# A change to a kernel

A Trainium2 kernel in raw Bass. Each change is traced through the code before it is run; then its result is given, and at the end why.

## The inputs

The reference program's inputs, by name, type and shape:

~~~text
L0_attn_a_x: float32 [8, 512, 128]
L0_attn_a_qkv_w: float32 [384, 128]
L0_attn_a_qkv_b: float32 [384]
L0_attn_a_proj_w: float32 [128, 128]
L0_attn_a_proj_b: float32 [128]
L0_attn_b_Wq: float32 [16, 128, 64]
L0_attn_b_Wk: float32 [16, 128, 64]
L0_attn_b_Wv: float32 [16, 128, 64]
L0_attn_b_Wo: float32 [16, 64, 128]
L0_attn_b_bq: float32 [16, 64]
L0_attn_b_bk: float32 [16, 64]
L0_attn_b_bv: float32 [16, 64]
L0_attn_b_bo: float32 [128]
L0_ffn_ln_gamma: float32 [128]
L0_ffn_ln_beta: float32 [128]
L0_ffn_fc1_q: int32 [128, 512]
L0_ffn_fc1_scales: float32 [1, 512]
L0_ffn_fc1_bias: float32 [512]
L0_ffn_fc2_q: int32 [512, 128]
L0_ffn_fc2_scales: float32 [4, 128]
L0_ffn_fc2_bias: float32 [128]
~~~

## The kernel

This version passes the check below. Parts that the changes do not touch are left out, as marked.

~~~python
from contextlib import ExitStack
import numpy as np
import concourse.bass as bass
from concourse import mybir
F32 = mybir.dt.float32
F32R = mybir.dt.float32r
BF16 = mybir.dt.bfloat16
I32 = mybir.dt.int32
ALU = mybir.AluOpType
ACT = mybir.ActivationFunctionType
AX = mybir.AxisListType
P = 128
D = 128
B, N = 8, 512
TT = N // P
BANK = 512
EPS = 1e-5
HA, DA = 16, 8
GH = 4
NG = HA // GH
HB, DB = 16, 64
NP = HB // 2
FF = 512
# ... lines 24 to 29 left out
def wait(eng, sem, v):
    if fits(v):
        eng.wait_ge(sem, v)
def waits(eng, met, *pairs):
    for _, n in pairs:
        if not isinstance(n, int):
            eng.compute_val(n)
    eng.wait_ge(*met)
    for sem, n in pairs:
        wait(eng, sem, n)
def mean_and_variance(nc, dve, stats_done, n, x_of_tile, stats, mv, consts):
    for t in range(TT):
        last = nc.vector.bn_stats(stats[:, t, :], x_of_tile(t))
# ... lines 43 to 45 left out
        last = nc.vector.bn_aggr(mv[:, t, :], stats[:, t, :])
# ... lines 47 to 53 left out
        last = nc.vector.tensor_scalar(out[:, t, :], x_of_tile(t), mv[:, t, 0:1], rstd[:, t:t + 1],
                                       ALU.subtract, ALU.mult)
    return last
def phase_a_inputs(nc, X, IDENT, d, scratch):
    q_d, k_d, v_d = scratch
    with ExitStack() as ctx:
        sb = lambda n, s, t: ctx.enter_context(nc.sbuf_tensor(n, s, t))
        ps = lambda n, s, t: ctx.enter_context(nc.psum_tensor(n, s, t))
        sem = lambda n: ctx.enter_context(nc.semaphore(n))
        W = sb("wa_raw", [P, 5, P], F32)
        WH = sb("wa_hi", [P, 4, P], F32R)
        WL = sb("wa_lo", [P, 4, P], F32R)
        BQK = sb("qk_bias", [P, 4], F32)
        BV = sb("v_bias", [P, P], F32)
# ... lines 68 to 74 left out
        XT = sb("xt", [P, N], F32)
        XTH = sb("xt_hi", [P, N], F32R)
        XTL = sb("xt_lo", [P, N], F32R)
# ... lines 78 to 83 left out
        pT = ps("p_xt", [P, N], F32)
        pQ = ps("p_qk", [P, 4, N], F32)
        pV = ps("p_v", [P, TT, P], F32)
        w_in = sem("a0_w_in")
        x_in = sem("a0_x_in")
        w_split = sem("a0_w_split")
# ... lines 90 to 206 left out
        def _(dve):
# ... lines 208 to 214 left out
            def stage_rest(c, ahead):
# ... lines 216 to 223 left out
                for g in range(NG):
                    src = pV[:, :, g * 32:(g + 1) * 32].rearrange("p t (h d) -> p t h d", h=GH)
                    bias = BV[:, g * 32:(g + 1) * 32].rearrange("p (h d) -> p h d", h=GH)
# ... lines 227 to 248 left out
def phase_a_attention(nc, IDENT, d, scratch, o_d):
    q_d, k_d, v_d = scratch
    SLOTS = B * NG
    with ExitStack() as ctx:
        sb = lambda n, s, t: ctx.enter_context(nc.sbuf_tensor(n, s, t))
        ps = lambda n, s, t: ctx.enter_context(nc.psum_tensor(n, s, t))
        sem = lambda n: ctx.enter_context(nc.semaphore(n))
# ... lines 256 to 260 left out
        NM = [sb(f"neg_max{r}", [P, TT, GH], F32) for r in range(2)]
        NMF = sb("neg_max_rows", [GH, N], F32)
        ZERO = sb("zero", [GH, N], F32)
        NMH = sb("neg_max_hi", [GH, N], F32R)
        NML = sb("neg_max_lo", [GH, N], F32R)
        OT = sb("o_t", [P, N], F32)
        SEL = sb("select_rows", [P, 36], F32)
        RD = sb("recip_den", [P, 4, GH], F32)
        OX = [sb(f"o_rows{r}", [32, GH, 16, DA], F32) for r in range(2)]
        pM = ps("p_max", [P, 2, N], F32)
        pS = [ps(f"p_scores{u}", [P, 2, N], F32) for u in range(2)]
        pO = ps("p_out", [P, N], F32)
        pX = ps("p_misc", [P, N], F32)
        stacks_set = sem("a_stacks_set")
# ... lines 275 to 277 left out
        sm_reduced = sem("a_sm_reduced")
        nm_turned = sem("a_nm_turned")
        nm_copied = sem("a_nm_copied")
        nm_split = sem("a_nm_split")
        st_filled = sem("a_st_filled")
        exp_done = sem("a_exp")
        pv_done = sem("a_pv")
# ... lines 285 to 301 left out
        def _(sp):
            sp.wait_ge(stacks_set, 5)
            def load(b, g):
                wait(sp, pv_done, (b * NG + g - NG) * TT + TT)
                sp.dma_start(Q[g][0:32].bitcast(F32), q_d[b, g * GH:(g + 1) * GH].rearrange("h r n -> r h n"))\
                    .then_inc(loaded[g], 16)
                sp.dma_start(K[g][0:32].bitcast(F32), k_d[b, g * GH:(g + 1) * GH].rearrange("h r n -> r h n"))\
                    .then_inc(loaded[g], 16)
                sp.dma_start(V[g][:], v_d[b, :, g]).then_inc(loaded[g], 16)
            def rows(b, g):
# ... lines 312 to 337 left out
        def _(pool):
            def split(b, g):
                n = b * NG + g
                pool.wait_ge(nm_copied, n + 1)
                pb, pg = batch_of(b, g, -1)
                wait(pool, rows_in[pg], (pb + 1) * 32)
                nc.gpsimd.tensor_tensor(NMH[:], NMF[:], ZERO[:], ALU.add).then_inc(nm_split, 1)
                pool.wait_ge(nm_split, n * 2 + 1)
                nc.gpsimd.tensor_tensor(NML[:], NMF[:], NMH[:].bitcast(F32), ALU.subtract).then_inc(nm_split, 1)
# ... lines 347 to 354 left out
        def _(pe):
            def smax_unit(b, g, h, qt):
                n = (b * NG + g) * 16 + h * TT + qt
                if h == 0 and qt == 0:
                    pe.wait_ge(loaded[g], (b + 1) * 48)
                wait(pe, sm_reduced, n - 1)
                nc.tensor.matmul(pM[:, qt % 2, :], Q[g][0:32, h, qt * P:(qt + 1) * P], K[g][0:32, h, :],
                                 start=True, stop=True).then_inc(sm_filled, 1)
# ... lines 363 to 371 left out
            def pv(b, g, kt):
                s = b * NG + g
                pe.wait_ge(exp_done, s * 8 + kt * 2 + 2)
                if kt == 0:
                    wait(pe, ot_copied, s)
                for h in range(GH):
                    last = nc.tensor.matmul(pO[32 * h:32 * h + 32, :], V[g][:, kt, h, :], PR[kt][:, h, :],
                                            start=(kt == 0), stop=(kt == TT - 1), skip_group_check=True)
                last.then_inc(pv_done, 1)
            def turn_max(b, g):
                s = b * NG + g
                pe.wait_ge(sm_reduced, s * 16 + 16)
                wait(pe, o_done, s - 2)
                for qt in range(TT):
                    last = nc.tensor.transpose(pX[0:GH, qt * P:(qt + 1) * P], NM[g % 2][:, qt, :], IDENT[:])
                last.then_inc(nm_turned, 1)
# ... lines 388 to 400 left out
            def body(b, first, last):
                for g in range(NG):
# ... lines 403 to 405 left out
                    ahead = not (last and g >= NG - 2)
# ... lines 407 to 454 left out
            def body(b, first, last):
                for g in range(NG):
                    for kt in range(TT):
                        exp_unit(b, g, kt, 0)
                        if kt == 0 and not (first and g == 0):
                            copy_out(*batch_of(b, g, -1))
                        exp_unit(b, g, kt, 1)
                        if kt == 0 and not (last and g == NG - 1):
                            copy_max(*batch_of(b, g, 1))
# ... lines 464 to 467 left out
        def _(dve):
            def reduce_unit(b, g, h, qt):
# ... lines 470 to 473 left out
                nc.vector.tensor_reduce(NM[g % 2][:, qt, h:h + 1], pM[:, qt % 2, :], AX.X, ALU.max,
                                        negate=True).then_inc(sm_reduced, 1)
            def finish(b, g):
# ... lines 477 to 479 left out
                nc.vector.reciprocal(RD[:], o[:, :, 32:36]).then_inc(o_recip, 1)
# ... lines 481 to 483 left out
                for m in range(4):
                    part = slice(32 * m, 32 * m + 32)
                    dst = OX[g % 2][:, :, m:16:4, :].rearrange("r h k d -> r k h d")
# ... lines 487 to 489 left out
            def body(b, first, last):
                for g in range(NG):
                    ahead = not (last and g >= NG - 2)
                    for h in range(GH):
                        if ahead:
                            for qt in range(TT):
                                reduce_unit(*batch_of(b, g, 2), h, qt)
                        if h == 1 and not (first and g == 0):
                            finish(*batch_of(b, g, -1))
# ... lines 499 to 501 left out
            last.then_inc(stacks_set, 1)
            dve.wait_ge(stacks_set, 1)
            for g in range(NG):
                nc.vector.memset(K[g][32:34].bitcast(F32), 1.0).then_inc(stacks_set, 1)
# ... lines 506 to 511 left out
def phase_ffn(nc, X, IDENT, d, name, attn=None, tail=None, out=None):
    with ExitStack() as ctx:
        sb = lambda n, s, t: ctx.enter_context(nc.sbuf_tensor(f"{name}_{n}", s, t))
        ps = lambda n, s, t: ctx.enter_context(nc.psum_tensor(f"{name}_{n}", s, t))
        sem = lambda n: ctx.enter_context(nc.semaphore(f"{name}_{n}"))
        Q1 = sb("fc1_q", [P, FF], I32)
# ... lines 518 to 539 left out
        pT = ps("p_t", [P, N], F32)
        pF = ps("p_f", [P, 2, N], F32)
        pZ = ps("p_z", [P, TT, P], F32)
        w_in = sem("w_in")
        w_deq = sem("w_deq")
        w_split = sem("w_split")
# ... lines 546 to 577 left out
        if tail is not None:
# ... lines 579 to 583 left out
            BV = sb("v_b", [P, NP], F32)
# ... lines 585 to 592 left out
            XTH = sb("xt_hi", [P, N], F32R)
            XTL = sb("xt_lo", [P, N], F32R)
# ... lines 595 to 617 left out
        def tiles(c):
# ... lines 619 to 627 left out
        def _(sp):
            sp.dma_start(Q1[:], d["fc1_q"]).then_inc(w_in, 16)
            sp.dma_start(S1[:], d["fc1_s"].partition_broadcast(P)).then_inc(w_in, 16)
            sp.dma_start(Q2[:], d["fc2_q"].rearrange("(f p) n -> p f n", p=P)).then_inc(w_in, 16)
            sp.dma_start(S2[:], d["fc2_s"].partition_broadcast(P)).then_inc(w_in, 16)
            sp.dma_start(GB[:], d["gb"]).then_inc(w_in, 16)
            sp.dma_start(B1[:], d["b1"]).then_inc(w_in, 16)
            sp.dma_start(B2[:], d["b2"].partition_broadcast(P)).then_inc(w_in, 16)
            if attn is not None:
                sp.dma_start(WP[:], d["wp"]).then_inc(w_in, 16)
                sp.dma_start(PB[:], d["bp"].partition_broadcast(P)).then_inc(w_in, 16)
            if tail is not None:
                sp.dma_start(WV[:], d["wv2"]).then_inc(w_in, 16)
                sp.dma_start(WO[:], d["wo"].rearrange("(p r) n -> r p n", r=P)).then_inc(w_in, 16)
                sp.dma_start(BV[:], d["bv2"]).then_inc(w_in, 16)
                sp.dma_start(BO[:], d["bo"].partition_broadcast(P)).then_inc(w_in, 16)
# ... lines 644 to 649 left out
            def keep(c):
                if tail is not None:
                    waits(sp, (w_in, 16 * W_LOADS), (xt_hi, c + 1))
                    sp.dma_start(XTH_all[:, bass.ds(c * N, N)].bitcast(F32), XTH[:].bitcast(F32)).then_inc(xt_kept, 16)
                    waits(sp, (w_in, 16 * W_LOADS), (xt_lo, c + 1))
                    sp.dma_start(XTL_all[:, bass.ds(c * N, N)].bitcast(F32), XTL[:].bitcast(F32)).then_inc(xt_kept, 16)
# ... lines 656 to 660 left out
            def body(c, ahead, behind):
                if ahead:
                    load_o(c + 1)
                if behind:
                    keep(c - 1)
# ... lines 666 to 669 left out
            if out is not None:
                with sp.Fori(0, B) as c:
                    sp.wait_ge(x_new, c + 1)
                    sp.dma_start(out[c].rearrange("(t p) d -> p t d", p=P), X[:, tiles(c), :]).then_inc(stored, 16)
                sp.wait_ge(stored, 16 * B)
        @block.gpsimd
        def _(pool):
            def bias_x(c):
                nc.gpsimd.tensor_tensor(X[:, tiles(c), :], X[:, tiles(c), :],
                                        PB[:].unsqueeze(1).broadcast_to([P, TT, P]), ALU.add).then_inc(biased, 1)
            def roots(c):
                def step(k, ins):
                    ins.then_inc(ln_root, 1)
                    waits(pool, (pool_set, 1), (ln_root, c * 5 + k))
                waits(pool, (pool_set, 1), (ln_mv, c + 1), (xn_ready, c))
# ... lines 685 to 692 left out
            def residual(c):
# ... lines 694 to 696 left out
                waits(pool, (pool_set, 1), (xs_ready, c + 1), (x_new, c))
                nc.gpsimd.tensor_tensor(XR[:], XS[:], X[:, tiles(c), :], ALU.add).then_inc(xr_ready, 1)
            def first(c):
# ... lines 700 to 703 left out
            def root3(c):
                waits(pool, (pool_set, 1), (ln3_mv, c + 1))
                nc.gpsimd.tensor_scalar(ve3[:], mv3[:, :, 1], EPS, None, ALU.add).then_inc(ln3_root, 1)
                pool.wait_ge(ln3_root, c + 1)
                nc.gpsimd.tensor_tensor(rstd3[:], ve3[:], minus_half[:], ALU.pow).then_inc(ln3_rstd, 1)
            def bias_out(c):
                waits(pool, (pool_set, 1), (xn3_ready, c + 1))
# ... lines 711 to 713 left out
            def body(c, ahead, behind):
                if ahead:
                    if attn is not None:
                        bias_x(c + 1)
                    roots(c + 1)
                if tail is not None:
                    root3(c)
                if ahead:
                    residual(c + 1)
                if tail is not None:
                    bias_out(c)
            nc.gpsimd.memset(minus_half[:], -0.5).then_inc(pool_set, 1)
            pool.wait_ge(pool_set, 1)
            pool.wait_ge(w_in, 16 * W_LOADS)
# ... lines 728 to 732 left out
        def _(act):
            def copy_ot(c):
                act.wait_ge(ot_turned, c + 1)
                wait(act, proj_done, c)
                nc.scalar.activation(OT[:], pT[:], ACT.Copy).then_inc(ot_copied, 1)
# ... lines 738 to 749 left out
            def turn_hi(c):
# ... lines 751 to 753 left out
                nc.scalar.activation(XTH[:], pT3[:], ACT.Copy).then_inc(xt_hi, 1)
            def v_left(c, t):
# ... lines 756 to 758 left out
                nc.scalar.activation(V[:, t, 0:N], pV[:, 0, :], ACT.Copy).then_inc(v_act, 1)
            def first(c):
# ... lines 761 to 763 left out
            def body(c, ahead, behind):
                if behind and tail is not None:
                    turn_hi(c - 1)
                silu(c, 0)
                silu(c, 1)
                if ahead and attn is not None:
                    copy_ot(c + 1)
                silu(c, 2)
                silu(c, 3)
                if behind and tail is not None:
                    for t in range(TT):
                        v_left(c - 1, t)
                if ahead:
                    copy_ht(c + 1)
# ... lines 778 to 782 left out
            act.wait_ge(w_in, 16 * W_LOADS)
            over_batches(act, first, None, body, behind)
        @block.tensor
        def _(pe):
# ... lines 787 to 792 left out
            def project(c):
                pe.wait_ge(ot_copied, c + 1)
                wait(pe, x_mid, c)
                for t in range(TT):
                    last = nc.tensor.matmul(pP[:, t, :], OT[:, t * P:(t + 1) * P], WP[:], start=True, stop=True)
                last.then_inc(proj_done, 1)
# ... lines 799 to 830 left out
            def values(c, t):
# ... lines 832 to 834 left out
                xt = slice(t * P, (t + 1) * P)
                for half in range(2):
                    w = slice(half * N, (half + 1) * N)
                    wait(pe, (v_act, v_dve)[half], c * TT + t)
# ... lines 839 to 842 left out
            def first(c):
# ... lines 844 to 847 left out
            def body(c, ahead, behind):
                if behind and tail is not None:
                    turn_xt(c - 1)
                fc1(c, 0)
                fc1(c, 1)
                if ahead and attn is not None:
                    turn_ot(c + 1)
                fc1(c, 2)
                fc1(c, 3)
                if ahead and attn is not None:
                    project(c + 1)
                if behind and tail is not None:
                    values(c - 1, 0)
                    values(c - 1, 1)
                fc2(c)
                if behind and tail is not None:
                    values(c - 1, 2)
                    values(c - 1, 3)
                if ahead:
                    turn_h(c + 1)
# ... lines 868 to 872 left out
            pe.wait_ge(w_split, 2 if tail is None else 4)
            pe.wait_ge(w_in, 16 * W_LOADS)
# ... lines 875 to 880 left out
            over_batches(pe, first, None, body, behind)
        @block.vector
        def _(dve):
            def x_middle(c):
                dve.wait_ge(proj_done, c + 1)
                dve.wait_ge(biased, c + 1)
                nc.vector.tensor_tensor(X[:, tiles(c), :], pP[:], X[:, tiles(c), :], ALU.add).then_inc(x_mid, 1)
            def tile_of(c):
                return lambda t: X[:, c * TT + t, :]
            def ln(c):
                if attn is not None:
                    x_middle(c)
                    waits(dve, (w_in, 16 * W_LOADS), (x_mid, c + 1), (ln_rstd, c * 2))
                else:
                    waits(dve, (w_in, 16 * W_LOADS), (ln_rstd, c * 2))
                mean_and_variance(nc, dve, ln_stats, c, tile_of(c), stats, mv, (w_in, 16 * W_LOADS)).then_inc(ln_mv, 1)
# ... lines 897 to 902 left out
            def split_h(c):
# ... lines 904 to 907 left out
                nc.vector.tensor_tensor(HTL[:], HT[:], HTH[:].bitcast(F32), ALU.subtract).then_inc(ht_lo, 1)
            def x_final(c):
                dve.wait_ge(fc2_done, c + 1)
                dve.wait_ge(xr_ready, c + 1)
                nc.vector.scalar_tensor_tensor(X[:, tiles(c), :], pZ[:], 0.5, XR[:], ALU.mult, ALU.add)\
                    .then_inc(x_new, 1)
            def ln3(c):
                waits(dve, (w_in, 16 * W_LOADS), (x_new, c + 1), (ln3_rstd, c))
                mean_and_variance(nc, dve, ln3_stats, c, tile_of(c), stats3, mv3, (w_in, 16 * W_LOADS)).then_inc(ln3_mv, 1)
# ... lines 917 to 920 left out
            def turn_lo(c):
# ... lines 922 to 924 left out
                nc.vector.tensor_tensor(XTL[:], pT3[:], XTH[:].bitcast(F32), ALU.subtract).then_inc(xt_lo, 1)
# ... lines 926 to 930 left out
            def first(c):
# ... lines 932 to 934 left out
            def body(c, ahead, behind):
                if behind and tail is not None:
                    turn_lo(c - 1)
                if ahead:
                    ln(c + 1)
                if behind and tail is not None:
                    v_right(c - 1, 0)
                    v_right(c - 1, 1)
                if ahead:
                    norms(c + 1)
                x_final(c)
                if tail is not None:
                    ln3(c)
                if behind and tail is not None:
                    v_right(c - 1, 2)
                    v_right(c - 1, 3)
                if tail is not None:
                    norm3(c)
                if ahead:
                    split_h(c + 1)
# ... lines 955 to 959 left out
            dve.wait_ge(w_in, 16 * W_LOADS)
            nc.vector.scalar_tensor_tensor(W1[:], Q1[:], -128.0, S1[:], ALU.add, ALU.mult).then_inc(w_deq, 1)
            nc.vector.scalar_tensor_tensor(W2[:], Q2[:], -128.0, S2[:], ALU.add, ALU.mult).then_inc(w_deq, 1)
            nc.vector.tensor_scalar(B2[:], B2[:], 0.5, None, ALU.mult).then_inc(w_deq, 3)
            dve.wait_ge(w_deq, 5)
            nc.vector.tensor_copy(W1H[:], W1[:]).then_inc(w_split, 1)
            dve.wait_ge(w_split, 1)
            nc.vector.tensor_tensor(W1L[:], W1[:], W1H[:].bitcast(F32), ALU.subtract).then_inc(w_split, 1)
            if tail is not None:
                nc.vector.tensor_copy(WVH[:], WV[:]).then_inc(w_split, 1)
                dve.wait_ge(w_split, 3)
                nc.vector.tensor_tensor(WVL[:], WV[:], WVH[:].bitcast(F32), ALU.subtract).then_inc(w_split, 1)
                for j in range(NP):
                    last = nc.vector.tensor_copy(BVB[:, j, :], BV[:, j:j + 1].broadcast_to([P, P]))
                last.then_inc(bias_wide, 1)
                dve.wait_ge(bias_sum, 1)
                nc.vector.tensor_tensor(BOV[:], pV[:, 0, 0:P], BO[:], ALU.add).then_inc(bias_total, 1)
            over_batches(dve, first, None, body, behind)
def phase_b_attention(nc, X, IDENT, d, XTH, XTL, v_d):
    with ExitStack() as ctx:
        sb = lambda n, s, t: ctx.enter_context(nc.sbuf_tensor(f"b_{n}", s, t))
        ps = lambda n, s, t: ctx.enter_context(nc.psum_tensor(f"b_{n}", s, t))
        sem = lambda n: ctx.enter_context(nc.semaphore(f"b_{n}"))
        K2R = 96
        R = range(2)
        WQK = [sb(f"w{r}", [P, 2, P], F32) for r in R]
        WH = [sb(f"w_hi{r}", [P, 2, P], F32R) for r in R]
        WL = [sb(f"w_lo{r}", [P, 2, P], F32R) for r in R]
        V = [sb(f"v{r}", [P, TT, P], F32) for r in R]
        Q1 = [sb(f"q1_{r}", [P, 2, N], F32R) for r in R]
        K1 = [sb(f"k1_{r}", [P, 2, N], F32R) for r in R]
        Q2 = [sb(f"q2_{r}", [K2R, 2, N], F32R) for r in R]
        K2 = [sb(f"k2_{r}", [K2R, 2, N], F32R) for r in R]
# ... lines 993 to 999 stand in the diff
        MK = sb("mask_k", [P, 3 * P], BF16)
        PA = [sb(f"probs_a{h}", [P, 2, N], F32) for h in R]
        PB = [sb(f"probs_b{h}", [P, N], F32) for h in R]
        DS = [sb(f"den_sum{h}", [P, N - P], F32) for h in R]
# ... lines 1004 to 1016 stand in the diff
        w_in = [sem(f"w_in{r}") for r in R]
        v_in = [sem(f"v_in{r}") for r in R]
        w_split = sem("w_split")
        q_mm = sem("q_mm")
        k_mm = sem("k_mm")
        hi_done = sem("hi")
        lo_done = sem("lo")
        copied = [sem(f"copied{r}") for r in R]
        sm_filled = sem("sm_filled")
        sm_reduced = sem("sm_reduced")
        nm_turned = sem("nm_turned")
        nm_split = sem("nm_split")
        rows_in = [sem(f"rows_in{r}") for r in R]
        st_filled = sem("st_filled")
        exp_done = sem("exp")
# ... lines 1032 to 1037 stand in the diff
        x_added = sem("x_added")
# ... lines 1039 to 1051 stand in the diff
            return (m, 0) if r == 1 else (m - 1, 1)
        def batch(m):
            return m // HALF
        def pair(m, r):
            return (m % HALF) * 2 + r
        def span(start, n):
            return slice(start, start + n) if isinstance(start, int) else bass.ds(start, n)
        @block.sync
        def _(sp):
# ... lines 1061 to 1098 stand in the diff
            def split(m, r):
                i = 2 * m + r
                pool.wait_ge(w_in[r], (m + 1) * 16)
                wait(pool, k_mm, i - 1)
                nc.gpsimd.tensor_tensor(WH[r][:], WQK[r][:], ZERO[:], ALU.add).then_inc(w_split, 1)
# ... lines 1104 to 1115 stand in the diff
                    for k in range(2):
# ... lines 1117 to 1139 stand in the diff
        @block.tensor
        def _(pe):
# ... lines 1142 to 1174 stand in the diff
                nc.tensor.matmul(bank[:, 0:n], Q1[r][:, h, qt * P:(qt + 1) * P], K1[r][:, h, 0:n],
                                 start=True, stop=False)
                nc.tensor.matmul(bank[:, qt * P:(qt + 1) * P], EYE[:], MQ[:], start=False, stop=True)\
                    .then_inc(sm_filled, 1)
# ... lines 1179 to 1185 stand in the diff
                    n = N - q0
                    bank = pA[:, kt * N:kt * N + n] if part == 0 else pB[:, (kt - 2) * 256:(kt - 2) * 256 + n]
                    keys = slice(kt * P, (kt + 1) * P)
                    nc.tensor.matmul(bank, K1[r][:, h, keys], Q1[r][:, h, q0:N], start=True, stop=False)
                    nc.tensor.matmul(bank, K2[r][:, h, keys], Q2[r][:, h, q0:N], start=False, stop=False)
                    if kt < 3:
                        last = nc.tensor.matmul(bank[:, 0:P], EYE[:], MK[:, P:2 * P], start=False, stop=True)
                    else:
                        last = nc.tensor.matmul(bank, EYE[:], MK[:, 0:2 * P], start=False, stop=True)
                last.then_inc(st_filled, 1)
            def pv(m, r, kt):
                i = 2 * m + r
                pe.wait_ge(exp_done, i * 4 + (3 if kt < 2 else 4))
                if kt == 0:
                    pe.wait_ge(v_in[r], (m + 1) * 16)
                    wait(pe, z_done, i)
                for h in R:
                    probs = PA[h][:, kt, 0:N - kt * P] if kt < 2 else \
                        PB[h][:, (kt - 2) * 256 + (kt - 2) * P:(kt - 1) * 256]
                    last = nc.tensor.matmul(pZ[h * DB:(h + 1) * DB, kt * P:N], V[r][:, kt, h * DB:(h + 1) * DB],
                                            probs, start=(kt == 0), stop=(kt == TT - 1), skip_group_check=True)
# ... lines 1207 to 1253 stand in the diff
            for h in R:
# ... lines 1255 to 1272 stand in the diff
                i = 2 * m + r
# ... lines 1274 to 1305 stand in the diff
                                                   hi[r][0:DB, h, :].bitcast(F32), ALU.add, ALU.subtract)\
                        .then_inc(lo_done, 1)
            def reduce_unit(m, r, h, qt):
                i = 2 * m + r
                dve.wait_ge(sm_filled, i * 8 + h * 4 + qt + 1)
                if h == 0 and qt == 0:
                    wait(dve, nm_turned, i - 1)
                nc.vector.tensor_reduce(NM[r][:, qt, h:h + 1], pM[:, qt % 2, 0:(qt + 1) * P], AX.X, ALU.max,
                                        negate=True).then_inc(sm_reduced, 1)
            def split_max(m, r):
                i = 2 * m + r
                dve.wait_ge(nm_turned, i + 1)
                if r == 0:
# ... lines 1319 to 1333 stand in the diff
            def add_out(m, r):
# ... lines 1335 to 1356 stand in the diff
            last_set.then_inc(stacks_set, 1)
            dve.wait_ge(stacks_set, 1)
            for r in R:
                last_set = nc.vector.memset(K2[r][DB:DB + 2].bitcast(F32), 1.0)
            last_set.then_inc(stacks_set, 1)
            dve.wait_ge(const_in, 48)
            low(0, 0, 0)
            low(0, 0, 1)
            for h in R:
                for qt in range(TT):
                    reduce_unit(0, 0, h, qt)
            split_max(0, 0)
            over_slots(dve, body)
            normalize_z(B * HALF - 1, 1)
            add_out(B * HALF - 1, 1)
def program(nc, d, out):
    q_d = nc.dram_tensor("q_stacks", (B, HA, 4 * DA, N), F32).ap()
    k_d = nc.dram_tensor("k_stacks", (B, HA, 4 * DA, N), F32).ap()
    va_d = nc.dram_tensor("v_first", (B, P, NG, TT, GH, 32), F32).ap()
    vb_d = nc.dram_tensor("v_second", (B, NP, P, TT, P), F32).ap()
    o_d = nc.dram_tensor("o_first", (HA, B, 32, P), F32).ap()
    with nc.sbuf_tensor("x", [P, B * TT, P], F32) as X, nc.sbuf_tensor("ident", [P, P], F32) as IDENT:
        phase_a_inputs(nc, X, IDENT, d, (q_d, k_d, va_d))
        phase_a_attention(nc, IDENT, d, (q_d, k_d, va_d), o_d)
        with nc.sbuf_tensor("xt_all_hi", [P, B * N], F32R) as XTH, nc.sbuf_tensor("xt_all_lo", [P, B * N], F32R) as XTL:
            phase_ffn(nc, X, IDENT, d, "f1", attn=o_d, tail=(XTH, XTL, vb_d))
            phase_b_attention(nc, X, IDENT, d, XTH, XTL, vb_d)
        phase_ffn(nc, X, IDENT, d, "f2", out=out)
def lay_out(i):
    wq, wk, wv = np.split(i["L0_attn_a_qkv_w"], 3, axis=0)
    bq, bk, bv = np.split(i["L0_attn_a_qkv_b"], 3)
    half = np.arange(D).reshape(HA, DA)
    half = np.roll(half, DA // 2, axis=1).reshape(D)
# ... lines 1390 to 1399 left out
    return {
        "x": c(i["L0_attn_a_x"]),
        "wa": c(np.stack([wq.T, wq[half].T, wk.T, wk[half].T, wv.T], 1)),
        "bqk": c(np.stack([bq, bq[half], bk, bk[half]], 1)),
# ... lines 1404 to 1416 left out
        "wqk2": c(np.stack([i["L0_attn_b_Wq"].transpose(1, 0, 2).reshape(D, NP, P),
                            i["L0_attn_b_Wk"].transpose(1, 0, 2).reshape(D, NP, P)], 2)),
        "wv2": c(i["L0_attn_b_Wv"].transpose(1, 0, 2).reshape(D, HB * DB)),
        "wo": c(i["L0_attn_b_Wo"].reshape(HB * DB, D)),
# ... lines 1421 to 1436 left out
~~~

## The check

Each version is built for the chip and then run in the instruction-level simulator with its race detector on. The run must end, and the outputs must be finite and agree with the reference within bounds. A version can fail by a data race, a semaphore race, a deadlock, NaN or inf, wrong values, a read of memory that it has not written, or a refusal by the build. The simulator fills memory that was never written with NaN and refuses most reads of bytes that still belong to an earlier tile.

## Change 1, to the kernel above

~~~diff
--- before.py
+++ after.py
@@ -993,7 +993,8 @@
         BQ = sb("bq", [DB, HB], F32)
         BK = sb("bk", [DB, HB], F32)
         WO = sb("wo", [P, NP, P], F32)
-        ONES = sb("ones", [P, DB], F32)
+        GATHER = sb("gather_den", [P, 2, 32], F32)
+        SPREAD = sb("spread_den", [P, TT, P], F32)
         ZERO = sb("zero", [P, 2, P], F32)
         EYE = sb("eye", [P, P], BF16)
         MQ = sb("mask_q", [P, P], BF16)
@@ -1004,13 +1005,15 @@
         NM = [sb(f"neg_max{r}", [P, TT, 2], F32) for r in R]
         NMH = sb("neg_max_hi", [2, N], F32R)
         NML = sb("neg_max_lo", [2, N], F32R)
-        RD = sb("recip_den", [P, N], F32)
+        RDC = sb("recip_den", [P, P], F32)
+        RD = sb("recip_den_rows", [P, N], F32)
         Z = [sb(f"z{r}", [P, N], F32) for r in R]
         pM = ps("p_max", [P, 2, N], F32)
         pA = ps("p_scores_a", [P, 2 * N], F32)
         pB = ps("p_scores_b", [P, N], F32)
         pZ = ps("p_z", [P, N], F32)
-        pU = [ps(f"p_misc{u}", [P, N], F32) for u in R]
+        pO = ps("p_out", [P, N], F32)
+        pT = ps("p_max_rows", [2, N], F32)
         const_in = sem("const_in")
         masks_set = sem("masks_set")
         stacks_set = sem("stacks_set")
@@ -1032,6 +1035,8 @@
         den_step = sem("den_step")
         pv_done = sem("pv")
         den_done = sem("den")
+        den_spread = sem("den_spread")
+        rd_copied = sem("recip_copied")
         recip_done = sem("recip")
         z_done = sem("z")
         wo_done = sem("wo_mm")
@@ -1039,13 +1044,13 @@
         block = ctx.enter_context(nc.Block())
         HALF = NP // 2
         def over_slots(eng, body):
-            body(0, 0, True, False)
-            body(0, 1, False, False)
+            body(0, 0, True, False, True)
+            body(0, 1, False, False, True)
             with eng.Fori(1, B * HALF - 1) as m:
-                body(m, 0, False, False)
-                body(m, 1, False, False)
-            body(B * HALF - 1, 0, False, False)
-            body(B * HALF - 1, 1, False, True)
+                body(m, 0, False, False, True)
+                body(m, 1, False, False, True)
+            body(B * HALF - 1, 0, False, False, False)
+            body(B * HALF - 1, 1, False, True, False)
         def next_of(m, r):
             return (m, 1) if r == 0 else (m + 1, 0)
         def before(m, r):
@@ -1061,38 +1066,40 @@
             sp.dma_start(BQ[:], d["bq2"]).then_inc(const_in, 16)
             sp.dma_start(BK[:], d["bk2"]).then_inc(const_in, 16)
             sp.dma_start(WO[:], d["wo"].rearrange("(j r) n -> r j n", r=P)).then_inc(const_in, 16)
-            def load(m, r):
-                i = 2 * m + r
+            def load_w(m, r):
+                now = pair(m, r) if isinstance(m, int) else sp.snap(pair(m, r))
+                waits(sp, (stacks_set, 2), (w_split, 2 * (2 * m + r) - 2))
+                sp.dma_start(WQK[r][:], d["wqk2"][:, now]).then_inc(w_in[r], 16)
+            def load_v(m, r):
                 now = pair(m, r) if isinstance(m, int) else sp.snap(pair(m, r))
                 rows_of = batch(m) if isinstance(m, int) else sp.snap(batch(m))
-                waits(sp, (stacks_set, 2), (w_split, 2 * i - 2))
-                sp.dma_start(WQK[r][:], d["wqk2"][:, now]).then_inc(w_in[r], 16)
-                waits(sp, (stacks_set, 2), (pv_done, 4 * i - 4))
+                waits(sp, (stacks_set, 2), (pv_done, 4 * (2 * m + r) - 4))
                 sp.dma_start(V[r][:], v_d[rows_of, now]).then_inc(v_in[r], 16)
             def copy_high(m, r):
-                i = 2 * m + r
-                sp.wait_ge(hi_done, 4 * i + 2)
+                sp.wait_ge(hi_done, 6 * (2 * m + r) + 2)
                 sp.dma_start(Q2[r][0:DB].bitcast(F32), Q1[r][0:DB].bitcast(F32)).then_inc(copied[r], 16)
-                sp.wait_ge(hi_done, 4 * i + 4)
-                sp.dma_start(K1[r][DB:2 * DB].bitcast(F32), K1[r][0:DB].bitcast(F32)).then_inc(copied[r], 16)
             def rows(m, r):
                 i = 2 * m + r
                 sp.wait_ge(nm_split, 2 * i + 1)
                 sp.dma_start(Q2[r][DB:DB + 1].bitcast(F32), NMH[:].bitcast(F32)).then_inc(rows_in[r], 16)
                 sp.wait_ge(nm_split, 2 * i + 2)
                 sp.dma_start(Q2[r][DB + 1:DB + 2].bitcast(F32), NML[:].bitcast(F32)).then_inc(rows_in[r], 16)
-            def body(m, r, first, last):
+            def body(m, r, first, last, ahead):
+                n = next_of(m, r)
+                if ahead:
+                    load_w(m + 1, r)
                 if not last:
-                    n = next_of(m, r)
-                    copy_high(*n)
-                    if not (isinstance(m, int) and m == B * HALF - 1):
-                        load(m + 1, r)
+                    load_v(*n)
                     rows(*n)
+                if ahead:
+                    copy_high(m + 1, r)
             sp.wait_ge(stacks_set, 2)
             for r in R:
-                load(0, r)
+                load_w(0, r)
+            load_v(0, 0)
             copy_high(0, 0)
             rows(0, 0)
+            copy_high(0, 1)
             over_slots(sp, body)
         @block.gpsimd
         def _(pool):
@@ -1104,12 +1111,14 @@
                 pool.wait_ge(w_split, 2 * i + 1)
                 nc.gpsimd.tensor_tensor(WL[r][:], WQK[r][:], WH[r][:].bitcast(F32), ALU.subtract)\
                     .then_inc(w_split, 1)
-            def body(m, r, first, last):
-                i = 2 * m + r
+            def body(m, r, first, last, ahead):
+                i = 2 * m + r
+                if ahead:
+                    split(m + 1, r)
                 for h in R:
                     n = i * 6 + h * 3
                     pool.wait_ge(exp_done, i * 4 + h * 2 + 1)
-                    wait(pool, den_done, i * 2 + h - 1)
+                    wait(pool, den_done, i)
                     nc.gpsimd.tensor_tensor(DS[h][:], PA[h][:, 0, P:N], PA[h][:, 1, 0:N - P], ALU.add)\
                         .then_inc(den_step, 1)
                     pool.wait_ge(exp_done, i * 4 + h * 2 + 2)
@@ -1117,23 +1126,26 @@
                         pool.wait_ge(den_step, n + k + 1)
                         nc.gpsimd.tensor_tensor(DS[h][:, P:N - P], DS[h][:, P:N - P],
                                                 PB[h][:, k * 256:k * 256 + 256], ALU.add).then_inc(den_step, 1)
-                if not last:
-                    if r == 0:
-                        split(m + 1, 0) if not (isinstance(m, int) and m == B * HALF - 1) else None
-                    else:
-                        split(m + 1, 1)
             nc.gpsimd.memset(MQ[:], MASKED).then_inc(masks_set, 1)
             nc.gpsimd.memset(MK[:, 0:2 * P], MASKED).then_inc(masks_set, 1)
-            nc.gpsimd.memset(ONES[:], 1.0).then_inc(masks_set, 1)
+            nc.gpsimd.memset(SPREAD[:], 1.0).then_inc(masks_set, 1)
+            nc.gpsimd.memset(GATHER[:], 0.0).then_inc(masks_set, 1)
             nc.gpsimd.memset(EYE[:], 1.0).then_inc(masks_set, 1)
             nc.gpsimd.memset(ZERO[:], 0.0).then_inc(masks_set, 1)
-            pool.wait_ge(masks_set, 5)
+            pool.wait_ge(masks_set, 6)
             nc.gpsimd.affine_select(out=MQ[:], in_=MQ[:], compare_op=ALU.is_gt, fill=0.0, base=0,
                                     pattern=[[1, P]], channel_multiplier=-1).then_inc(masks_set, 1)
             nc.gpsimd.affine_select(out=MK[:, P:2 * P], in_=MK[:, P:2 * P], compare_op=ALU.is_gt, fill=0.0,
                                     base=0, pattern=[[-1, P]], channel_multiplier=1).then_inc(masks_set, 1)
             nc.gpsimd.affine_select(out=EYE[:], in_=EYE[:], compare_op=ALU.is_equal, fill=0.0, base=0,
                                     pattern=[[-1, P]], channel_multiplier=1).then_inc(masks_set, 1)
+            nc.gpsimd.affine_select(out=SPREAD[:].rearrange("p t (h c) -> p t h c", h=2),
+                                    in_=SPREAD[:].rearrange("p t (h c) -> p t h c", h=2),
+                                    compare_op=ALU.is_equal, fill=0.0, base=0,
+                                    pattern=[[-32, TT], [-16, 2], [0, DB]], channel_multiplier=1)\
+                .then_inc(masks_set, 1)
+            nc.gpsimd.memset(GATHER[:, 0, 0:16], 1.0).then_inc(masks_set, 1)
+            nc.gpsimd.memset(GATHER[:, 1, 16:32], 1.0).then_inc(masks_set, 1)
             for r in R:
                 split(0, r)
             over_slots(pool, body)
@@ -1142,33 +1154,28 @@
             def project(m, r, qk):
                 i = 2 * m + r
                 pe.wait_ge(w_split, 2 * i + 2)
-                if qk == 0:
-                    wait(pe, nm_split, 2 * i)
-                    wait(pe, recip_done, i - 1)
-                else:
-                    wait(pe, x_added, i - 2)
+                wait(pe, sm_reduced, 8 * i - 1 + qk)
                 xt = span(batch(m) * N, N)
-                u = pU[1 - qk]
-                nc.tensor.matmul(u[:], WH[r][:, qk, :], XTH[:, xt], start=True, stop=False)
-                nc.tensor.matmul(u[:], WL[r][:, qk, :], XTH[:, xt], start=False, stop=False)
-                nc.tensor.matmul(u[:], WH[r][:, qk, :], XTL[:, xt], start=False, stop=True)\
+                u = pM[:, qk, :]
+                nc.tensor.matmul(u, WH[r][:, qk, :], XTH[:, xt], start=True, stop=False)
+                nc.tensor.matmul(u, WL[r][:, qk, :], XTH[:, xt], start=False, stop=False)
+                nc.tensor.matmul(u, WH[r][:, qk, :], XTL[:, xt], start=False, stop=True)\
                     .then_inc((q_mm, k_mm)[qk], 1)
-            def out_product(m, r, projected):
+            def out_product(m, r):
                 i = 2 * m + r
                 pe.wait_ge(z_done, i + 1)
-                pe.wait_ge(hi_done, 4 * projected)
-                pe.wait_ge(lo_done, 4 * projected)
-                wait(pe, x_added, i)
                 for t in range(TT):
-                    last = nc.tensor.matmul(pU[0][:, t * P:(t + 1) * P], Z[r][:, t * P:(t + 1) * P],
+                    last = nc.tensor.matmul(pO[:, t * P:(t + 1) * P], Z[r][:, t * P:(t + 1) * P],
                                             WO[:, pair(m, r), :], start=True, stop=True)
                 last.then_inc(wo_done, 1)
             def smax_unit(m, r, h, qt):
                 i = 2 * m + r
-                if qt == 0:
-                    if h == 0:
-                        pe.wait_ge(copied[r], (m + 1) * 32)
+                if h == 0 and qt == 0:
+                    pe.wait_ge(hi_done, i * 6 + 5)
+                    pe.wait_ge(lo_done, i * 4 + 2)
+                elif h == 0 and qt == 1:
                     pe.wait_ge(lo_done, i * 4 + 4)
+                    pe.wait_ge(hi_done, i * 6 + 6)
                 wait(pe, sm_reduced, i * 8 + h * 4 + qt - 1)
                 n = max((qt + 1) * P, 256)
                 bank = pM[:, qt % 2, :]
@@ -1179,7 +1186,10 @@
             def scores(m, r, h, part):
                 i = 2 * m + r
                 if h == 0 and part == 0:
+                    pe.wait_ge(copied[r], (m + 1) * 16)
                     pe.wait_ge(rows_in[r], (m + 1) * 32)
+                if h == 0 and part == 1:
+                    wait(pe, recip_done, i)
                 wait(pe, exp_done, i * 4 + h * 2 + part - 1)
                 for kt in (2 * part, 2 * part + 1):
                     q0 = min(kt * P, 256)
@@ -1207,47 +1217,60 @@
                 last.then_inc(pv_done, 1)
             def denominators(m, r):
                 i = 2 * m + r
+                pe.wait_ge(exp_done, i * 4 + 4)
                 for h in R:
                     pe.wait_ge(den_step, i * 6 + h * 3 + 3)
-                    rows = pU[1][h * DB:(h + 1) * DB, :]
-                    nc.tensor.matmul(rows[:, 0:P], ONES[:], PA[h][:, 0, 0:P], start=True, stop=True)
-                    nc.tensor.matmul(rows[:, P:N], ONES[:], DS[h][:], start=True, stop=True).then_inc(den_done, 1)
+                    for t in range(TT):
+                        sums = PA[h][:, 0, 0:P] if t == 0 else DS[h][:, (t - 1) * P:t * P]
+                        last = nc.tensor.matmul(pB[32 * t:32 * t + 32, 0:P], GATHER[:, h, :], sums,
+                                                start=(h == 0), stop=(h == 1), skip_group_check=True)
+                last.then_inc(den_done, 1)
+            def spread(m, r):
+                i = 2 * m + r
+                pe.wait_ge(recip_done, i + 1)
+                wait(pe, x_added, i)
+                for t in range(TT):
+                    last = nc.tensor.matmul(pO[:, t * P:(t + 1) * P], SPREAD[:, t, :], RDC[:],
+                                            start=True, stop=True)
+                last.then_inc(den_spread, 1)
             def turn_max(m, r):
                 i = 2 * m + r
                 pe.wait_ge(sm_reduced, i * 8 + 8)
-                pe.wait_ge(hi_done, 4 * i + 4)
+                wait(pe, nm_split, 2 * i)
                 for qt in range(TT):
-                    last = nc.tensor.transpose(pU[1][0:2, qt * P:(qt + 1) * P], NM[r][:, qt, :], IDENT[:])
+                    last = nc.tensor.transpose(pT[:, qt * P:(qt + 1) * P], NM[r][:, qt, :], IDENT[:])
                 last.then_inc(nm_turned, 1)
-            def body(m, r, first, last):
-                nm_, nr = next_of(m, r)
+            def body(m, r, first, last, ahead):
+                n = next_of(m, r)
+                def smax(h, *tiles):
+                    if not last:
+                        for qt in tiles:
+                            smax_unit(*n, h, qt)
+                scores(m, r, 0, 0)
+                if not first:
+                    spread(*before(m, r))
+                scores(m, r, 0, 1)
+                smax(0, 0, 1)
+                scores(m, r, 1, 0)
+                smax(0, 2, 3)
+                if not first:
+                    out_product(*before(m, r))
+                scores(m, r, 1, 1)
+                smax(1, 0, 1)
+                pv(m, r, 0)
+                smax(1, 2)
+                pv(m, r, 1)
+                smax(1, 3)
+                pv(m, r, 2)
                 if not last:
-                    project(nm_, nr, 0)
-                scores(m, r, 0, 0)
-                if not last:
-                    project(nm_, nr, 1)
-                scores(m, r, 0, 1)
-                scores(m, r, 1, 0)
-                if not first:
-                    out_product(*before(m, r), 2 * m + r + (1 if last else 2))
-                scores(m, r, 1, 1)
-                pv(m, r, 0)
-                if not last:
-                    for h in R:
-                        for qt in range(TT):
-                            smax_unit(nm_, nr, h, qt)
-                            if h == 1 and qt == 0:
-                                pv(m, r, 1)
-                    turn_max(nm_, nr)
-                else:
-                    pv(m, r, 1)
-                pv(m, r, 2)
+                    turn_max(*n)
+                if ahead:
+                    project(m + 1, r, 0)
+                    project(m + 1, r, 1)
                 pv(m, r, 3)
-                if not last:
-                    pe.wait_ge(nm_split, (2 * m + r + 1) * 2 + 2)
                 denominators(m, r)
             pe.wait_ge(const_in, 48)
-            pe.wait_ge(masks_set, 8)
+            pe.wait_ge(masks_set, 12)
             pe.wait_ge(stacks_set, 2)
             project(0, 0, 0)
             project(0, 0, 1)
@@ -1255,18 +1278,29 @@
                 for qt in range(TT):
                     smax_unit(0, 0, h, qt)
             turn_max(0, 0)
+            project(0, 1, 0)
+            project(0, 1, 1)
             over_slots(pe, body)
-            out_product(B * HALF - 1, 1, 2 * B * HALF)
+            spread(B * HALF - 1, 1)
+            out_product(B * HALF - 1, 1)
         @block.scalar
         def _(act):
-            def high(m, r, qk):
-                i = 2 * m + r
-                act.wait_ge((q_mm, k_mm)[qk], i + 1)
-                wait(act, st_filled, 4 * (i - 1))
-                dst, bias = ((Q1, BQ), (K1, BK))[qk]
-                for h in R:
-                    nc.scalar.activation(dst[r][0:DB, h, :], pU[1 - qk][h * DB:(h + 1) * DB, :], ACT.Identity,
-                                         bias=bias[:, bias_col(m, r, h)]).then_inc(hi_done, 1)
+            def high(m, r):
+                i = 2 * m + r
+                for n, (qk, half) in enumerate(((0, 0), (1, 0), (1, 1))):
+                    if n < 2:
+                        act.wait_ge((q_mm, k_mm)[qk], i + 1)
+                        wait(act, st_filled, 4 * (i - 1))
+                    dst, bias = ((Q1, BQ), (K1, BK))[qk]
+                    for h in R:
+                        nc.scalar.activation(dst[r][half * DB:(half + 1) * DB, h, :],
+                                             pM[h * DB:(h + 1) * DB, qk, :], ACT.Identity,
+                                             bias=bias[:, bias_col(m, r, h)]).then_inc(hi_done, 1)
+            def copy_recip(m, r):
+                i = 2 * m + r
+                act.wait_ge(den_spread, i + 1)
+                wait(act, z_done, i)
+                nc.scalar.activation(RD[:], pO[:], ACT.Copy).then_inc(rd_copied, 1)
             def bias_col(m, r, h):
                 return span(pair(m, r) * 2 + h, 1)
             def exp_unit(m, r, h, part):
@@ -1274,32 +1308,32 @@
                 act.wait_ge(st_filled, i * 4 + h * 2 + part + 1)
                 if part == 0:
                     wait(act, pv_done, 4 * i)
-                    wait(act, den_done, 2 * i)
+                    wait(act, den_done, i)
                     nc.scalar.activation(PA[h][:].rearrange("p a n -> p (a n)")[:, 0:2 * N - P], pA[:, 0:2 * N - P],
                                          ACT.Exp, scale=SCALE_B).then_inc(exp_done, 1)
                 else:
                     nc.scalar.activation(PB[h][:], pB[:], ACT.Exp, scale=SCALE_B).then_inc(exp_done, 1)
-            def body(m, r, first, last):
-                n = next_of(m, r)
-                if not last:
-                    high(*n, 0)
+            def body(m, r, first, last, ahead):
                 exp_unit(m, r, 0, 0)
-                if not last:
-                    high(*n, 1)
+                if not first:
+                    copy_recip(*before(m, r))
                 exp_unit(m, r, 0, 1)
                 exp_unit(m, r, 1, 0)
                 exp_unit(m, r, 1, 1)
+                if ahead:
+                    high(m + 1, r)
             act.wait_ge(const_in, 48)
-            high(0, 0, 0)
-            high(0, 0, 1)
+            high(0, 0)
+            high(0, 1)
             over_slots(act, body)
+            copy_recip(B * HALF - 1, 1)
         @block.vector
         def _(dve):
             def low(m, r, qk):
                 i = 2 * m + r
                 for h in R:
-                    dve.wait_ge(hi_done, i * 4 + qk * 2 + h + 1)
-                    src, hi, bias = ((pU[1], Q1, BQ), (pU[0], K1, BK))[qk]
+                    dve.wait_ge(hi_done, i * 6 + qk * 2 + h + 1)
+                    src, hi, bias = ((pM[:, 0, :], Q1, BQ), (pM[:, 1, :], K1, BK))[qk]
                     dst = Q1[r][DB:2 * DB, h, :] if qk == 0 else K2[r][0:DB, h, :]
                     nc.vector.scalar_tensor_tensor(dst, src[h * DB:(h + 1) * DB, :],
                                                    bias[:, span(pair(m, r) * 2 + h, 1)],
@@ -1319,15 +1353,18 @@
                     wait(dve, rows_in[1], m * 32)
                 else:
                     dve.wait_ge(rows_in[0], (m + 1) * 32)
-                nc.vector.tensor_copy(NMH[:], pU[1][0:2, :]).then_inc(nm_split, 1)
+                nc.vector.tensor_copy(NMH[:], pT[:]).then_inc(nm_split, 1)
                 dve.wait_ge(nm_split, 2 * i + 1)
-                nc.vector.tensor_tensor(NML[:], pU[1][0:2, :], NMH[:].bitcast(F32), ALU.subtract)\
+                nc.vector.tensor_tensor(NML[:], pT[:], NMH[:].bitcast(F32), ALU.subtract)\
                     .then_inc(nm_split, 1)
+            def recip_den(m, r):
+                i = 2 * m + r
+                dve.wait_ge(den_done, i + 1)
+                wait(dve, den_spread, i)
+                nc.vector.reciprocal(RDC[:], pB[:, 0:P]).then_inc(recip_done, 1)
             def normalize_z(m, r):
                 i = 2 * m + r
-                dve.wait_ge(den_done, 2 * i + 2)
-                nc.vector.reciprocal(RD[:], pU[1][:]).then_inc(recip_done, 1)
-                dve.wait_ge(recip_done, i + 1)
+                dve.wait_ge(rd_copied, i + 1)
                 dve.wait_ge(pv_done, 4 * i + 4)
                 wait(dve, wo_done, i - 1)
                 nc.vector.tensor_tensor(Z[r][:], pZ[:], RD[:], ALU.mult).then_inc(z_done, 1)
@@ -1335,22 +1372,24 @@
                 i = 2 * m + r
                 dve.wait_ge(wo_done, i + 1)
                 xb = X[:, span(batch(m) * TT, TT), :]
-                nc.vector.tensor_tensor(xb, pU[0][:].rearrange("p (t n) -> p t n", t=TT), xb, ALU.add)\
+                nc.vector.tensor_tensor(xb, pO[:].rearrange("p (t n) -> p t n", t=TT), xb, ALU.add)\
                     .then_inc(x_added, 1)
-            def body(m, r, first, last):
+            def body(m, r, first, last, ahead):
                 n = next_of(m, r)
-                if not first:
-                    normalize_z(*before(m, r))
                 if not last:
                     low(*n, 0)
                     low(*n, 1)
                 if not first:
-                    add_out(*before(m, r))
-                if not last:
-                    for h in R:
+                    normalize_z(*before(m, r))
+                for h in R:
+                    if not last:
                         for qt in range(TT):
                             reduce_unit(*n, h, qt)
+                    if h == 0 and not first:
+                        add_out(*before(m, r))
+                if not last:
                     split_max(*n)
+                recip_den(m, r)
             for r in R:
                 nc.vector.memset(Q2[r][:].bitcast(F32), 0.0)
                 last_set = nc.vector.memset(K2[r][:].bitcast(F32), 0.0)
~~~

### Trace

1. Hunks in order.
- Buffers: `ONES` goes; `GATHER` [P,2,32], `SPREAD` [P,TT,P] and `RDC` [P,P] come. `pU` (two banks) becomes `pO` and `pT`.
- Semaphores: `den_spread` and `rd_copied` come.
- `over_slots`: a fifth argument, the flag `ahead`.
- SP: `load` splits into `load_w` and `load_v`; the K1 DMA goes.
- Pool: `split` moves two slots ahead; `den_done` now counts slots; masks count to 12.
- PE: `project` writes `pM`; `denominators` writes `pB`; `spread` is new; the body is interleaved.
- ACT: `high` makes six writes per slot; `copy_recip` is new.
- DVE: `recip_den` is split from `normalize_z`; `low` reads `pM`; `add_out` moves between reduces.

2. PSUM space: pM 2, pA 2, pB 1, pZ 1, pO 1, pT 1 give exactly 8 banks, the number the Trainium skill gives per partition. SBUF grows by about 2.5 KiB in a phase that is far from full in its printed buffers. Space closes.

3. Constants. Six memsets come before `pool.wait_ge(masks_set, 6)`. Then come three old selects, one SPREAD select and two GATHER memsets, giving 12, and PE waits for 12. The GATHER ones overwrite zeros that the wait on 6 ordered. SPREAD keeps 1 where k - 32t - 16h = 0, so column p = 64h+c of tile t picks row 32t+16h.

4. Values of the denominators. `pB[32 * t:32 * t + 32, 0:P]` receives `GATHER[:, h, :]` times the sums of query tile t. Rows 32t+16h to +15 hold head h's denominator. Does h=1's matmul lose h=0's bits? Each t has its own quadrant, h=0 starts it and h=1 accumulates, so no later start hits that quadrant. DS columns (t-1)*128 to t*128 are query tile t, since DS begins at query 128. All 128 rows of `RDC` are positive reciprocals. `spread` yields 1/den of head h on rows 64h to 64h+63, the layout of `pZ`. Values agree.

5. pB reuse. Slot i's `denominators` waits `exp_done, i * 4 + 4`, so both ACT reads of pB are over. `recip_den` waits `den_done, i + 1`. Slot i+1's part 1 scores wait `recip_done` for i+1. Slot 0 needs 0. RDC is rewritten only after `den_spread, i`, the spread of slot i-1. Closed.

6. pO reuse. `spread` of slot i waits `x_added, i`, so the add of i-1 has read pO. `copy_recip` reads after `den_spread, i + 1`. `out_product` waits `z_done, i + 1`, and Z waited `rd_copied, i + 1`, so the ACT read is over. RD is rewritten only after `z_done, i`. Closed.

7. pM as projection space. Slot s: Q goes to bank 0 after `sm_reduced` 8s-1, K to bank 1 after 8s. Slot s-1's reduce number 8s-1 is qt=2 (bank 0), and number 8s is qt=3 (bank 1). For s=1 the waits are 7 and 8. Then smax unit 0 of s overwrites bank 0 after hi 6s+5 and lo 4s+2. Q reads end at hi 6s+2 and lo 4s+2; K1 of head 0 is whole at hi 6s+5. Unit 1 waits lo 4s+4 and hi 6s+6, the end of all bank 1 reads and head 1's last K1 half. Closed.

8. Overwrites of Q1, K1, K2 and Q2. `high` for slot s waits `st_filled, 4 * (i - 1)`, which ends slot s-2's scores, the last users of that r. `low` and `copy_high` follow `hi_done` and so inherit it. The old Q2 DMA read Q1 before `copied`, which those scores awaited. `copied` counts 16 per slot and r, matching one DMA. K2 is complete for scores through smax's lo 4s+4, earlier on PE.

9. Do ACT and DVE meet in one bank while projecting? `low` for K, h=0 starts at hi 6s+3 and reads `pM[0:64, 1, :]`. ACT's third pass (half=1, h=0) reads the same partitions of bank 1, and nothing orders the two. In the prologue ACT does K h1 while DVE does low K h0, then starts the repeat read; overlap is plausible. The Trainium skill's PSUM page says two engines on one bank × quadrant collide, reads against reads included. Both accesses only read, so there is no data hazard; but a detector that models bank conflicts between reads would report it. This stays open, and the old DMA copy of K1 had avoided it.

10. Other bank pairs. Q passes: DVE reads rows 0:64 while ACT reads 64:128, different quadrants. PE fills bank 1 while ACT reads bank 0, different banks. `pT` is written after `nm_split, 2 * i`, so the previous split has read it.

11. SP counts at slot i. `load_w` for i+2 waits w_split 2i+2, the split of slot i. `load_v` for i+1 waits pv_done 4i, the end of slot i-1, which shares r. Prologue loads supply slots 0 and 1's weights and slot 0's V. The last pair has ahead False, and (31,1)'s weights came in body(30,1). Pool's `split` of i+2 waits `k_mm` i+1, the projection of slot i. DS is rewritten after `den_done, i`.

12. Deadlock, middle slot i. PE: scores, then spread(i-1) needs recip_done i, from the end of DVE body i-1. Smax(i+1) needs hi(i+1) from ACT body i-1 and lo from the start of DVE body i. DVE's normalize needs rd_copied, which ACT gives after its first exp and the spread; both are issued. DVE reduces head 0, then `add_out` needs wo_done i. PE issues out_product after all four head 0 units, so it is reached. Smax(1,2) then needs head 1 reduces, which follow. Project(i+2) needs the Pool split at the body's start, fed by SP's first line. ACT's `high` comes after all exps, so denominators get exp_done 4i+4. Rows precede copy_high on SP. No cycle.

13. Ends. Slot 0 skips spread and out_product. The last slot's `recip_den` runs, then the epilogue spread waits x_added 63, given by add_out of slot 62 in the last DVE body. `copy_recip`, `normalize_z` and `add_out` finish slot 63.

14. Weighing. Counts, values and ordering close. The riskiest new access is ACT's third K pass, next to DVE's `low` reads in bank 1; its later overwrite by PE is closed by `pe.wait_ge(hi_done, i * 6 + 6)`. The only open fault is that read-against-read overlap, possible as B if the check counts conflicts between reads. A pass is the likelier forecast.

Verdict before the run: it passes the check (chance of passing: 70 in 100).

### Result

The version failed with a data race.

~~~text
PsumBankConflict: PSUM bank conflict (core 0): DVE READ(b_p_max) and the earlier Activation READ(b_p_max) both use PSUM bank 1, partitions 0-31, and nothing orders them: the earlier instruction is Activation instruction #449 and engine DVE is only synchronized with Activation instructions through #447.
Prior Instruction I-5737 : ACT Activation out=[dt.float32r@b_k1_0_set+65536:[[1024, 64], [1, 512]]] in=[dt.float32@b_p_max_set+512:[[1024, 64], [1, 512]], dt.float32@b_bk_set:[[16, 64], [1, 1]], 1, 0] func=ActivationFunctionType.Identity  update:S[b_hi]++1
Current Instruction I-5978 : DVE TensorScalarPtr wait:S[b_hi]>=3 out=[dt.float32r@b_k2_0_set:[[1024, 64], [1, 512]]] in=[dt.float32@b_p_max_set+512:[[1024, 64], [1, 512]], dt.float32@b_bk_set:[[16, 64], [1, 1]], dt.float32@b_k1_0_set:[[1024, 64], [1, 512]]] op0=AluOpType.add reverse0=False op1=AluOpType.subtract reverse1=False apply_transpose=False is_tensor_scalar_addr=False is_scalar_tensor_tensor=True is_tensor_tensor_scan=False negate_second_output=False  update:S[b_lo]++1
~~~

## Trying a fix

Step 9 found it. Activation #449 is the third pass's head 0 read, raising `hi_done` to 5; DVE's `b_hi >= 3` covers only #447. Each K `low` must await its head's second read: `6i+5`, then `6i+6`. Q passes already match.

~~~diff
--- before.py
+++ after.py
@@ -1333,5 +1333,5 @@
                 i = 2 * m + r
                 for h in R:
-                    dve.wait_ge(hi_done, i * 6 + qk * 2 + h + 1)
+                    dve.wait_ge(hi_done, i * 6 + qk * 4 + h + 1)
                     src, hi, bias = ((pM[:, 0, :], Q1, BQ), (pM[:, 1, :], K1, BK))[qk]
                     dst = Q1[r][DB:2 * DB, h, :] if qk == 0 else K2[r][0:DB, h, :]
~~~

Q keeps counts 1 and 2; K now waits for 5 and 6, so both ACT reads of each head's bank 1 quadrants precede DVE's. ACT's `high` waits on no later `low`, so no cycle forms, and smax already awaits these counts. No space or increment changes. The remaining risk is a second fault, such as a conflict or semaphore race inside the loops, that the first one hid; the recounted `pB`, `pO` and `pT` handovers close. Chance of passing: 88 in 100.

The patched version passed the check.

The run confirms that waits of `6i+5` and `6i+6` order both ACT reads of each K half before DVE's; the patched version was not run on a chip. It cures the fault. The cost is two overlaps, each of reads in different quadrants: DVE's K head 0 step can no longer run beside ACT's read of K head 1 that raises the count to `6i+4`, nor its K head 1 step beside ACT's repeated read of head 0 that raises it to `6i+5`.

## Why change 1 failed

The deciding rule, from the Trainium skill's PSUM page, is that two engines must not meet on one bank and quadrant, reads against reads included. Before the change ACT read each K half once, and the upper K1 rows came by DMA from SBUF, so `low`'s wait covered every ACT read of the half that it reads. The skill reports an error status and wrong data when ScalarE and VectorE reads overlap, so a chip would be harmed if the two coincide; not run.

The trace in hindsight. Step 9 found the pair and quoted the read-against-read rule. Step 14 then made it depend on whether "the check counts conflicts between reads" and forecast a pass. The check runs with its race detector on, and the cited page includes such reads, so with no ordering wait no further condition was needed. Step 9's "no data hazard" is also wrong for a chip, since that page gives wrong data for colliding reads.

Step 7's counts hold in the patched version too, where the order of ACT's reads is unchanged. Step 14's "Counts, values and ordering close" contradicts step 9. Step 1's "`split` moves two slots ahead" is inexact: the removed lines already called `split(m + 1, 0)` and `split(m + 1, 1)`, so only its place moved, from the end of the body to the start.

To carry over. When a change adds an access to PSUM on one engine, a read included, check that every access of another engine to the same bank and quadrant is ordered before it or after it. Where a semaphore gives that order, recount the value at which the last of the earlier accesses ends.
